# A change to a kernel

A Trainium2 kernel in Tile for eight cores. Each change is traced through the code before it is run; then its result is given, and at the end why.

## The inputs

From the reference program:

~~~python
kernel_name = 'mk_xattn_seq_d1_seqx_r2_ba63a2'
~~~

The reference program's inputs, by name, type and shape, before any split over the cores:

~~~text
x: bfloat16 [16, 512, 512]
ctx_1024: bfloat16 [16, 77, 512]
mask_BxS_ff1: bfloat16 [16, 512]
L0_xattn_Wq: bfloat16 [512, 512]
L0_xattn_bq: bfloat16 [512]
L0_xattn_Wk: bfloat16 [512, 512]
L0_xattn_bk: bfloat16 [512]
L0_xattn_Wv: bfloat16 [512, 512]
L0_xattn_bv: bfloat16 [512]
L0_xattn_Wg: bfloat16 [1024, 512]
L0_xattn_bg: bfloat16 [512]
~~~

## The kernel

This version passes the check below.

~~~python
import concourse.bass as bass
from concourse import libnrt, mybir
from concourse.libnrt import PhysicalAddress, get_dma_mask_from_physical
from concourse.masks import make_identity
BF = mybir.dt.bfloat16
F32 = mybir.dt.float32
ALU = mybir.AluOpType
AF = mybir.ActivationFunctionType
AX = mybir.AxisListType
ET = mybir.EngineType
CORES = 8
ARMS = 128
B = 2
D = 512
KC = 4
L = 77
ORDER = """
QB WT0 eQB eWT0 WT1 WT2 eWT1 eWT2 WT3 CT eWT3 eCT M1a M1b BI eM1a K0 eBI eM1b T00 eK0 T01 eT00.ACT K1 eT01.DVE
KW0 eK1 T10 eKW0 T11 eT10.DVE V0 eT11.ACT S0 eV0 X0 S1 E0 AC0 X1 eAC0 N0 VG0 E1 W0 N1 KW1 eVG0 eW0 GB0 A0 eKW1
G0 MK H0 W1 A1 th0 eW1 G1 y0 H1 o0 V1 th1 A2 G2 y1 o1 H2 eV1 A3 th2 G3 y2 H3 o2 T20 th3 T21 VG1 eT20.DVE
eT21.ACT y3 o3 S2 eVG1 AC1 X2 T30 eAC1 GB1 eT30.DVE E2 T31 eT31.DVE N2 S3 W2 X3 eW2 E3 A4 G4 N3 H4 A5 th4 G5
y4 H5 o4 W3 th5 eW3 y5 A6 G6 o5 H6 A7 th6 G7 y6 H7 o6 th7 y7 o7
"""
SL = 64
WARM = 5
J = 4
SCALE = 1.0 / float(D) ** 0.5
def input_shard_spec():
    every = ("core_a", "core_b", "hbm")
    return {
        "x": (every, None, None),
        "ctx_1024": (every, None, None),
        "mask_BxS_ff1": (every, None),
    }
def _phys_of_logical():
    return {libnrt.physical_to_logical_core_id(k, 0): k for k in range(ARMS)}
def kernel(tc, ins, outs):
    nc = tc.nc
    x, ctx, mask = ins["x"], ins["ctx_1024"], ins["mask_BxS_ff1"]
    wq, wk, wv, wg = (ins["L0_xattn_W" + n] for n in "qkvg")
    bq, bk, bv, bg = (ins["L0_xattn_b" + n] for n in "qkvg")
    out = outs[0]
    with (
        tc.tile_pool(name="sb", bufs=1) as sb,
        tc.tile_pool(name="wk", bufs=3) as wkp,
        tc.tile_pool(name="ps_t", bufs=2, space=bass.MemoryType.PSUM) as ps_t,
        tc.tile_pool(name="ps_m", bufs=2, space=bass.MemoryType.PSUM) as ps_m,
        tc.tile_pool(name="ps_g", bufs=2, space=bass.MemoryType.PSUM) as ps_g,
        tc.tile_pool(name="ps_a", bufs=2, space=bass.MemoryType.PSUM) as ps_a,
        tc.manual_schedule(engines={ET.PE, ET.DVE, ET.Activation, ET.SP}),
    ):
        m1 = sb.tile([128, CORES, 5 * SL], BF, name="m1")
        big = sb.tile([128, CORES, B * J * D], BF, name="big")
        ctx_s = sb.tile([L, B, D], BF, name="ctx_s")
        wk_s = sb.tile([128, KC, D], BF, name="wk_s")
        wq_s = sb.tile([128, KC, D], BF, name="wq_s")
        wv_s = sb.tile([128, KC, D], BF, name="wv_s")
        wg1_s = sb.tile([128, KC, SL], BF, name="wg1_s")
        wg2_s = sb.tile([128, KC, D], BF, name="wg2_s")
        x_s = sb.tile([128, B, J, D], BF, name="x_s")
        bq_row = sb.tile([KC, 128], BF, name="bq_row")
        brow = sb.tile([2 * KC, 128], BF, name="brow")
        bg_s = sb.tile([128, SL], BF, name="bg_s")
        msk = sb.tile([128, B, J], BF, name="msk")
        mskf = sb.tile([128, B, J], F32, name="mskf")
        ident = sb.tile([128, 128], BF, name="ident")
        zero = sb.tile([128, D], BF, name="zero")
        act0 = sb.tile([128, 1], F32, name="act0")
        mean = sb.tile([128, 128], BF, name="mean")
        nc.vector.memset(zero[:], 0.0)
        nc.vector.memset(mean[:], 1.0 / 128)
        make_identity(nc, ident[:])
        rows = lambda w: w.rearrange("(k p) d -> p k d", p=128)
        xr = x.rearrange("b (p j) d -> p b j d", j=J)
        wgr = rows(wg)
        wqr = rows(wq)
        by_chunk = lambda b_: b_.rearrange("(c p) -> c p", p=128)
        nc.sync.dma_start(out=wq_s[:, :, :256], in_=wqr[:, :, :256])
        nc.sync.dma_start(out=bq_row[:], in_=by_chunk(bq))
        nc.sync.dma_start(out=wq_s[:, :, 256:], in_=wqr[:, :, 256:])
        nc.sync.dma_start(out=ctx_s[:], in_=ctx.rearrange("b k d -> k b d"))
        nc.sync.dma_start(out=wk_s[:], in_=rows(wk))
        nc.sync.dma_start(out=x_s[:, 0], in_=xr[:, 0])
        nc.sync.dma_start(out=wv_s[:], in_=rows(wv))
        nc.sync.dma_start(out=wg2_s[:], in_=wgr[:, KC:])
        late = [
            nc.sync.dma_start(out=x_s[:, 1], in_=xr[:, 1]),
            nc.sync.dma_start(out=msk[:], in_=mask.rearrange("b (p j) -> p b j", j=J)),
        ]
        pid = nc.scalar.partition_id()
        nc.scalar.dma_start(out=wg1_s[:], in_=wgr[:, :KC, bass.ds(pid * SL, SL)])
        nc.scalar.dma_start(out=bg_s[:], in_=bg[bass.ds(pid * SL, SL)].unsqueeze(0).to_broadcast([128, SL]))
        nc.scalar.dma_start(out=brow[:KC, :], in_=by_chunk(bk))
        nc.scalar.dma_start(out=brow[KC:, :], in_=by_chunk(bv))
        nc.scalar.activation(act0[:], zero[:, :1], AF.Exp)
        for _ in range(WARM):
            pw = ps_a.tile([128, D], F32, tag="a")
            nc.tensor.matmul(pw[:], lhsT=zero[:, :128], rhs=zero[:], start=True, stop=True)
        wqT = sb.tile([128, KC, D], BF, name="wqT")
        pay = sb.tile([128, 5 * SL], BF, name="pay")
        ctxT = sb.tile([128, KC, B * L], BF, name="ctxT")
        bcol = sb.tile([128, 2 * KC], F32, name="bcol")
        bqb = sb.tile([128, KC, 128], BF, name="bqb")
        kpT = [sb.tile([128, KC, L], BF, name=f"kpT{b}") for b in range(B)]
        vpT = [sb.tile([128, KC, L], BF, name=f"vpT{b}") for b in range(B)]
        ks = [sb.tile([128, 5, L], BF, name=f"ks{b}") for b in range(B)]
        vh = [sb.tile([L, D], BF, name=f"vh{b}") for b in range(B)]
        vga = [sb.tile([L, D], BF, name=f"vga{b}") for b in range(B)]
        vg = [sb.tile([L, D], BF, name=f"vg{b}") for b in range(B)]
        xT = [sb.tile([128, KC, 256], BF, name=f"xT{p}") for p in range(4)]
        wT = [sb.tile([L, 2, 128], BF, name=f"wT{p}") for p in range(4)]
        mx, ex, sm, soft, ths, ys = {}, {}, {}, {}, {}, {}
        pt = {}
        step = {}
        def define(f):
            step[f.__name__] = f
        def copy(eng, out, in_):
            (nc.scalar.copy if eng == "ACT" else nc.vector.tensor_copy)(out, in_)
        @define
        def WT(ec):
            p = pt["WT", ec] = ps_t.tile([128, KC, 128], BF, tag="t", name=f"WT{ec}")
            for cc in range(KC):
                nc.tensor.transpose(p[:, cc, :], wq_s[:, cc, ec * 128 : (ec + 1) * 128], ident[:])
        @define
        def eWT(ec):
            nc.vector.tensor_copy(wqT[:, ec, :], pt["WT", ec][:].rearrange("p k c -> p (k c)"))
        @define
        def QB():
            p = pt["QB"] = ps_t.tile([128, KC], BF, tag="t", name="QB")
            nc.tensor.transpose(p[:], bq_row[:], ident[:KC, :KC])
        @define
        def eQB():
            nc.vector.tensor_copy(bqb[:], pt["QB"][:].unsqueeze(2).to_broadcast([128, KC, 128]))
        @define
        def BI():
            p = pt["BI"] = ps_t.tile([128, 2 * KC], BF, tag="t", name="BI")
            nc.tensor.transpose(p[:], brow[:], ident[: 2 * KC, : 2 * KC])
        @define
        def eBI():
            nc.vector.tensor_scalar(bcol[:, :KC], pt["BI"][:, :KC], SCALE, None, op0=ALU.mult)
            nc.vector.tensor_copy(bcol[:, KC:], pt["BI"][:, KC:])
        @define
        def CT():
            p = pt["CT"] = ps_t.tile([128, KC, B, L + 1], BF, tag="t", name="CT")
            for kc in range(KC):
                for b in range(B):
                    nc.tensor.transpose(p[:, kc, b, :L], ctx_s[:, b, kc * 128 : (kc + 1) * 128], ident[:L, :L])
        @define
        def eCT():
            nc.vector.tensor_copy(ctxT[:].rearrange("p k (b l) -> p k b l", b=B), pt["CT"][:, :, :, :L])
        @define
        def M1a():
            p = pt["M1"] = ps_m.tile([128, 5, SL], F32, tag="m", name="M1")
            for cc in range(KC):
                for ec in range(KC):
                    nc.tensor.matmul(
                        p[:, cc, :], lhsT=wqT[:, ec, cc * 128 : (cc + 1) * 128], rhs=wg1_s[:, ec, :],
                        start=ec == 0, stop=ec == KC - 1,
                    )
        @define
        def M1b():
            for ec in range(KC):
                nc.tensor.matmul(
                    pt["M1"][:, KC, :], lhsT=bqb[:, ec, :], rhs=wg1_s[:, ec, :], start=ec == 0, stop=ec == KC - 1
                )
        @define
        def eM1a():
            nc.scalar.copy(pay[:, : KC * SL], pt["M1"][:, :KC, :].rearrange("p k c -> p (k c)"))
        @define
        def eM1b():
            made = nc.vector.tensor_tensor(pay[:, KC * SL :], pt["M1"][:, KC, :], bg_s[:], op=ALU.add)
            for load in late:
                tc.add_manual_dep(
                    load.ins, made.ins.name,
                    mybir.DependencyInfo(mybir.DependencyClass.Sync, mybir.DependencyReason.DATA),
                    reason="the exchange goes first",
                )
            cc.remote_dma_broadcast_einops(m1[:], pay[:], remote_sem=cc.sems[-1], repeat="R p f -> S p R f")
            cc.wait_inc(cc.sems[-1], 16, acquire=[m1[:]])
        def along_keys(w, b, name):
            p = pt[name, b] = ps_m.tile([128, KC, L], F32, tag="m", name=f"{name}{b}")
            for dc in range(KC):
                for kc in range(KC):
                    nc.tensor.matmul(
                        p[:, dc, :], lhsT=w[:, kc, dc * 128 : (dc + 1) * 128], rhs=ctxT[:, kc, b * L : (b + 1) * L],
                        start=kc == 0, stop=kc == KC - 1,
                    )
        @define
        def K(b):
            along_keys(wk_s, b, "K")
        @define
        def eK(b):
            nc.vector.scalar_tensor_tensor(
                kpT[b][:], pt["K", b][:], SCALE, bcol[:, :KC].unsqueeze(2).to_broadcast([128, KC, L]),
                op0=ALU.mult, op1=ALU.add,
            )
        @define
        def KW(b):
            p = pt["KW", b] = ps_m.tile([128, 5, L], F32, tag="m", name=f"KW{b}")
            for cc_ in range(5):
                for ec in range(KC):
                    lhsT = wqT[:, ec, cc_ * 128 : (cc_ + 1) * 128] if cc_ < KC else bqb[:, ec, :]
                    nc.tensor.matmul(
                        p[:, cc_, :], lhsT=lhsT, rhs=kpT[b][:, ec, :], start=ec == 0, stop=ec == KC - 1
                    )
        @define
        def eKW(b):
            nc.scalar.copy(ks[b][:], pt["KW", b][:])
        @define
        def T(p, h):
            b, j = divmod(2 * p + h, J)
            q = pt["T", p, h] = ps_t.tile([128, KC, 128], BF, tag="t", name=f"T{p}{h}")
            for kc in range(KC):
                nc.tensor.transpose(q[:, kc, :], x_s[:, b, j, kc * 128 : (kc + 1) * 128], ident[:])
        @define
        def eT(p, h, eng):
            copy(eng, xT[p][:, :, h * 128 : (h + 1) * 128], pt["T", p, h][:])
        @define
        def S(p):
            sc = pt["S", p] = ps_m.tile([128, 2, L], F32, tag="m", name=f"S{p}")
            for h in range(2):
                for kc in range(KC):
                    nc.tensor.matmul(
                        sc[:, h, :], lhsT=xT[p][:, kc, h * 128 : (h + 1) * 128], rhs=ks[p // 2][:, kc, :],
                        start=kc == 0, stop=False,
                    )
                nc.tensor.matmul(sc[:, h, :], lhsT=mean[:], rhs=ks[p // 2][:, KC, :], start=False, stop=True)
        @define
        def X(p):
            mx[p] = sb.tile([128, 2], F32, name=f"mx{p}")
            nc.vector.reduce_max(mx[p][:], pt["S", p][:], axis=AX.X, negate=True)
        @define
        def E(p):
            ex[p] = sb.tile([128, 2, L], F32, name=f"e{p}")
            sm[p] = sb.tile([128, 2], F32, name=f"sm{p}")
            for h in range(2):
                nc.scalar.activation(
                    ex[p][:, h, :], pt["S", p][:, h, :], AF.Exp, bias=mx[p][:, h : h + 1],
                    accum_out=sm[p][:, h : h + 1],
                )
        @define
        def N(p):
            nc.vector.reciprocal(sm[p][:], sm[p][:])
            soft[p] = sb.tile([128, 2, L], BF, name=f"w{p}")
            nc.vector.tensor_tensor(
                soft[p][:], ex[p][:], sm[p][:].unsqueeze(2).to_broadcast([128, 2, L]), op=ALU.mult
            )
        @define
        def W(p):
            q = pt["W", p] = ps_t.tile([L, 2, 128], BF, tag="t", name=f"W{p}")
            for h in range(2):
                nc.tensor.transpose(q[:, h, :], soft[p][:, h, :], ident[:])
        @define
        def eW(p):
            nc.vector.tensor_copy(wT[p][:], pt["W", p][:])
        @define
        def V(b):
            along_keys(wv_s, b, "V")
        @define
        def eV(b):
            nc.vector.tensor_tensor(
                vpT[b][:], pt["V", b][:], bcol[:, KC:].unsqueeze(2).to_broadcast([128, KC, L]), op=ALU.add
            )
        @define
        def AC(b):
            q = pt["AC", b] = ps_t.tile([L, KC, 128], BF, tag="t", name=f"AC{b}")
            for kc in range(KC):
                nc.tensor.transpose(q[:, kc, :], vpT[b][:, kc, :], ident[:])
        @define
        def eAC(b):
            nc.scalar.mul(vh[b][:], pt["AC", b][:].rearrange("l k c -> l (k c)"), 0.5)
        @define
        def VG(b):
            q = pt["VG", b] = ps_m.tile([L, D], F32, tag="m", name=f"VG{b}")
            for kc in range(KC):
                nc.tensor.matmul(q[:], lhsT=vpT[b][:, kc, :], rhs=wg2_s[:, kc, :], start=kc == 0, stop=kc == KC - 1)
        @define
        def eVG(b):
            nc.scalar.copy(vga[b][:], pt["VG", b][:])
        @define
        def GB(b):
            nc.vector.tensor_tensor(
                vg[b][:].rearrange("l (r c) -> l r c", c=SL), vga[b][:].rearrange("l (r c) -> l r c", c=SL),
                m1[:L, :, KC * SL :], op=ALU.add,
            )
        @define
        def MK():
            nc.vector.tensor_copy(mskf[:], msk[:])
        @define
        def A(t):
            p, h = divmod(t, 2)
            q = pt["A", t] = ps_a.tile([128, D], F32, tag="a", name=f"A{t}")
            nc.tensor.matmul(q[:], lhsT=wT[p][:, h, :], rhs=vh[t // J][:], start=True, stop=True)
        @define
        def G(t):
            p, h = divmod(t, 2)
            q = pt["G", t] = ps_g.tile([128, D], F32, tag="g", name=f"G{t}")
            for kc in range(KC):
                nc.tensor.matmul(
                    q[:].rearrange("p (r c) -> p r c", c=SL), lhsT=xT[p][:, kc, h * 128 : (h + 1) * 128],
                    rhs=m1[:, :, kc * SL : (kc + 1) * SL], start=kc == 0, stop=False,
                )
        @define
        def H(t):
            p, h = divmod(t, 2)
            nc.tensor.matmul(pt["G", t][:], lhsT=wT[p][:, h, :], rhs=vg[t // J][:], start=False, stop=True)
        @define
        def th(t):
            ths[t] = wkp.tile([128, D], BF, tag="th", name=f"th{t}")
            nc.scalar.activation(ths[t][:], pt["G", t][:], AF.Tanh, scale=0.5)
        @define
        def y(t):
            ys[t] = wkp.tile([128, D], BF, tag="y", name=f"y{t}")
            nc.vector.scalar_tensor_tensor(ys[t][:], ths[t][:], 1.0, pt["A", t][:], op0=ALU.add, op1=ALU.mult)
        @define
        def o(t):
            b, j = divmod(t, J)
            nc.vector.scalar_tensor_tensor(
                pieces[t][:], ys[t][:], mskf[:, b, j : j + 1], x_s[:, b, j, :], op0=ALU.mult, op1=ALU.add
            )
        pieces = [sb.tile([128, D], BF, name=f"o{t}") for t in range(8)]
        NP = len(pieces)
        with tc.collective(
            replica_groups=[list(range(CORES))], shared_outs=[m1[:], big[:]], sems=1 + (CORES - 1) * NP
        ) as cc:
            for name in ORDER.split():
                name, *eng = name.split(".")
                what = name if name in step else name.rstrip("0123456789")
                step[what](*map(int, name[len(what) :]), *eng)
            first = [t * D for t in range(NP)]
            dst = out.rearrange("(r b) (p j) d -> r p b j d", b=B, j=J)
            dst_p = out.rearrange("(r b) (p j) d -> p r b j d", b=B, j=J)
            phys = _phys_of_logical()
            order = ((1,), (4, 5), (2, 3), (6, 7))
            sem = lambda r, k: cc.sems[(r - 1) * NP + k]
            for arm in tc.SwitchCoreId([ET.Pool, ET.SP], n=ARMS):
                me = int(arm) % ARMS
                rank = arm.logical % CORES
                base = arm.logical - rank
                root = phys[base]
                if rank:
                    pa = PhysicalAddress.from_phys(root)
                    for k, pc in enumerate(pieces):
                        cc.remote_dma(
                            big[:, rank, first[k] : first[k] + D], pc[:],
                            remote_sem=sem(rank, k), pid=pa.pnc, routing_id=pa.rid,
                            dma_engine_mask=get_dma_mask_from_physical(me, root),
                        )
                else:
                    cc.wait_entry_barrier(synchronizes=[big[:]])
                    for k in range(NP):
                        b, j = divmod(k, J)
                        nc.sync.dma_start(out=dst[0][:, b, j, :], in_=pieces[k][:])
                        for rs in order:
                            for r in rs:
                                mask_r = get_dma_mask_from_physical(phys[base + r], root)
                                cc.wait_inc(
                                    sem(r, k), mask_r.bit_count(), acquire=[big[:, r, first[k] : first[k] + D]]
                                )
                            nc.sync.dma_start(
                                out=dst_p[:, rs[0] : rs[-1] + 1, b, j, :],
                                in_=big[:, rs[0] : rs[-1] + 1, first[k] : first[k] + D],
                            )
~~~

## The check

Each version is built for the chip and then run in the instruction-level simulator with its race detector on. The run must end, and the outputs must be finite and agree with the reference within bounds. A version can fail by a data race, a semaphore race, a deadlock, NaN or inf, wrong values, a read of memory that it has not written, or a refusal by the build. The simulator fills memory that was never written with NaN and refuses most reads of bytes that still belong to an earlier tile. Tile gives a tile its slot at its first write; tiles of one tag take their slots in the order in which the code first writes them, while other ready work may be reordered; a deadlock over slots is found when the kernel is built.

## Change 1, to the kernel above

~~~diff
--- before.py
+++ after.py
@@ -15,14 +15,13 @@
 KC = 4
 L = 77
 ORDER = """
-QB WT0 eQB eWT0 WT1 WT2 eWT1 eWT2 WT3 CT eWT3 eCT M1a M1b BI eM1a K0 eBI eM1b T00 eK0 T01 eT00.ACT K1 eT01.DVE
-KW0 eK1 T10 eKW0 T11 eT10.DVE V0 eT11.ACT S0 eV0 X0 S1 E0 AC0 X1 eAC0 N0 VG0 E1 W0 N1 KW1 eVG0 eW0 GB0 A0 eKW1
-G0 MK H0 W1 A1 th0 eW1 G1 y0 H1 o0 V1 th1 A2 G2 y1 o1 H2 eV1 A3 th2 G3 y2 H3 o2 T20 th3 T21 VG1 eT20.DVE
-eT21.ACT y3 o3 S2 eVG1 AC1 X2 T30 eAC1 GB1 eT30.DVE E2 T31 eT31.DVE N2 S3 W2 X3 eW2 E3 A4 G4 N3 H4 A5 th4 G5
-y4 H5 o4 W3 th5 eW3 y5 A6 G6 o5 H6 A7 th6 G7 y6 H7 o6 th7 y7 o7
+Z9 Z6 QB BI eBI eQB Z5 CT0 eCT0 Z9 Z1 WT0 WT1 K0 eWT0 eWT1 WT3 WT2 eWT3 eWT2 T00 eK0 M1a eT00.ACT M1b KW0 eM1a
+eM1b T01 eKW0 V0 eT01.DVE S0 eV0 X0 AC0 VG0 E0 eAC0 N0 G0 MK eVG0 W0 eW0 T11 H0 eT11.DVE A0 th0 T10 G1
+eT10.DVE y0 T31 o0 T20 S1 eT20.ACT eT31.DVE A1 X1 H1 CT1 E1 G2 eCT1 th1 N1 V1 y1 H2 o1 K1 th2 W1 G3 eK1 eW1
+eV1 A2 H3 y2 KW1 th3 o2 A3 eKW1 T21 y3 AC1 eT21.ACT VG1 o3 eAC1 S2 eVG1 G4 X2 E2 G5 N2 H5 W2 H4 eW2 T30 th4 A4
+eT30.DVE A5 th5 y4 S3 G6 o4 X3 y5 G7 E3 o5 H7 N3 H6 th6 W3 eW3 th7 A7 A6 y6 o6 y7 o7
 """
 SL = 64
-WARM = 5
 J = 4
 SCALE = 1.0 / float(D) ** 0.5
 def input_shard_spec():
@@ -75,27 +74,26 @@
         wgr = rows(wg)
         wqr = rows(wq)
         by_chunk = lambda b_: b_.rearrange("(c p) -> c p", p=128)
+        nc.sync.dma_start(out=ctx_s[:, 0], in_=ctx[0])
+        nc.sync.dma_start(out=wk_s[:], in_=rows(wk))
         nc.sync.dma_start(out=wq_s[:, :, :256], in_=wqr[:, :, :256])
-        nc.sync.dma_start(out=bq_row[:], in_=by_chunk(bq))
         nc.sync.dma_start(out=wq_s[:, :, 256:], in_=wqr[:, :, 256:])
-        nc.sync.dma_start(out=ctx_s[:], in_=ctx.rearrange("b k d -> k b d"))
-        nc.sync.dma_start(out=wk_s[:], in_=rows(wk))
-        nc.sync.dma_start(out=x_s[:, 0], in_=xr[:, 0])
+        nc.sync.dma_start(out=x_s[:, 0, :2], in_=xr[:, 0, :2])
         nc.sync.dma_start(out=wv_s[:], in_=rows(wv))
         nc.sync.dma_start(out=wg2_s[:], in_=wgr[:, KC:])
         late = [
+            nc.sync.dma_start(out=msk[:], in_=mask.rearrange("b (p j) -> p b j", j=J)),
+            nc.sync.dma_start(out=x_s[:, 0, 2:], in_=xr[:, 0, 2:]),
+            nc.sync.dma_start(out=ctx_s[:, 1], in_=ctx[1]),
             nc.sync.dma_start(out=x_s[:, 1], in_=xr[:, 1]),
-            nc.sync.dma_start(out=msk[:], in_=mask.rearrange("b (p j) -> p b j", j=J)),
         ]
+        nc.scalar.dma_start(out=brow[:KC, :], in_=by_chunk(bk))
+        nc.scalar.dma_start(out=bq_row[:], in_=by_chunk(bq))
+        nc.scalar.dma_start(out=brow[KC:, :], in_=by_chunk(bv))
         pid = nc.scalar.partition_id()
         nc.scalar.dma_start(out=wg1_s[:], in_=wgr[:, :KC, bass.ds(pid * SL, SL)])
         nc.scalar.dma_start(out=bg_s[:], in_=bg[bass.ds(pid * SL, SL)].unsqueeze(0).to_broadcast([128, SL]))
-        nc.scalar.dma_start(out=brow[:KC, :], in_=by_chunk(bk))
-        nc.scalar.dma_start(out=brow[KC:, :], in_=by_chunk(bv))
         nc.scalar.activation(act0[:], zero[:, :1], AF.Exp)
-        for _ in range(WARM):
-            pw = ps_a.tile([128, D], F32, tag="a")
-            nc.tensor.matmul(pw[:], lhsT=zero[:, :128], rhs=zero[:], start=True, stop=True)
         wqT = sb.tile([128, KC, D], BF, name="wqT")
         pay = sb.tile([128, 5 * SL], BF, name="pay")
         ctxT = sb.tile([128, KC, B * L], BF, name="ctxT")
@@ -105,7 +103,6 @@
         vpT = [sb.tile([128, KC, L], BF, name=f"vpT{b}") for b in range(B)]
         ks = [sb.tile([128, 5, L], BF, name=f"ks{b}") for b in range(B)]
         vh = [sb.tile([L, D], BF, name=f"vh{b}") for b in range(B)]
-        vga = [sb.tile([L, D], BF, name=f"vga{b}") for b in range(B)]
         vg = [sb.tile([L, D], BF, name=f"vg{b}") for b in range(B)]
         xT = [sb.tile([128, KC, 256], BF, name=f"xT{p}") for p in range(4)]
         wT = [sb.tile([L, 2, 128], BF, name=f"wT{p}") for p in range(4)]
@@ -140,14 +137,18 @@
             nc.vector.tensor_scalar(bcol[:, :KC], pt["BI"][:, :KC], SCALE, None, op0=ALU.mult)
             nc.vector.tensor_copy(bcol[:, KC:], pt["BI"][:, KC:])
         @define
-        def CT():
-            p = pt["CT"] = ps_t.tile([128, KC, B, L + 1], BF, tag="t", name="CT")
-            for kc in range(KC):
-                for b in range(B):
-                    nc.tensor.transpose(p[:, kc, b, :L], ctx_s[:, b, kc * 128 : (kc + 1) * 128], ident[:L, :L])
-        @define
-        def eCT():
-            nc.vector.tensor_copy(ctxT[:].rearrange("p k (b l) -> p k b l", b=B), pt["CT"][:, :, :, :L])
+        def CT(b):
+            p = pt["CT", b] = ps_t.tile([128, KC, L + 1], BF, tag="t", name=f"CT{b}")
+            for kc in range(KC):
+                nc.tensor.transpose(p[:, kc, :L], ctx_s[:, b, kc * 128 : (kc + 1) * 128], ident[:L, :L])
+        @define
+        def eCT(b):
+            nc.vector.tensor_copy(ctxT[:, :, b * L : (b + 1) * L], pt["CT", b][:, :, :L])
+        @define
+        def Z(n):
+            for _ in range(n):
+                q = ps_a.tile([128, D], F32, tag="a")
+                nc.tensor.matmul(q[:, :128], lhsT=zero[:, :128], rhs=zero[:, :128], start=True, stop=True)
         @define
         def M1a():
             p = pt["M1"] = ps_m.tile([128, 5, SL], F32, tag="m", name="M1")
@@ -276,11 +277,8 @@
                 nc.tensor.matmul(q[:], lhsT=vpT[b][:, kc, :], rhs=wg2_s[:, kc, :], start=kc == 0, stop=kc == KC - 1)
         @define
         def eVG(b):
-            nc.scalar.copy(vga[b][:], pt["VG", b][:])
-        @define
-        def GB(b):
             nc.vector.tensor_tensor(
-                vg[b][:].rearrange("l (r c) -> l r c", c=SL), vga[b][:].rearrange("l (r c) -> l r c", c=SL),
+                vg[b][:].rearrange("l (r c) -> l r c", c=SL), pt["VG", b][:].rearrange("l (r c) -> l r c", c=SL),
                 m1[:L, :, KC * SL :], op=ALU.add,
             )
         @define
~~~

### Trace

1. The diff, hunk by hunk.
 - `ORDER` is rewritten. This alters the issue order on PE, DVE and ACT under `tc.manual_schedule`, and so the first-write order in tags `t`, `m`, `g`, `a`, `th`, `y`. `WARM` goes.
 - Input loads: `ctx_s` is split by batch, `x_s[:, 0]` is split into j 0..1 and j 2..3, and `late` grows to four loads. `brow` and `bq_row` move to the front of the scalar queue. The five warm matmuls in tag `a` go.
 - The `vga` tiles go.
 - `CT`/`eCT` take a batch argument (tag `t`, shape [128, 4, 78] bf16). The new `Z(n)` writes tag `a`.
 - `eVG` becomes a DVE add from PSUM `VG` and SBUF `m1`. `GB` goes.

2. Do the new names parse? `Z9` is not a key, so `rstrip` gives `Z` and the call is `Z(9)`. `CT0` gives `CT(0)`, and `T31` gives `T(3, 1)`. `M1a` is a key itself. `GB` no longer appears in `ORDER`. All names resolve.

3. Loads. `CT(0)` reads `ctx_s[:, 0]` from the first sync load, and `CT(1)` reads the late load of `ctx[1]`. Each lands as [77, 512], which fits `[L, D]`. `T(0,0)` and `T(0,1)` read j 0 and 1 of batch 0, the early part; `T(1,1)` and `T(1,0)` read j 3 and 2, the late part. `BI` reads `brow` rows 0..3 and 4..7, both loaded. `bq_row` is loaded before `QB` needs it. Every byte has a writer traced earlier.

4. Can the late loads make a cycle? They depend on `made` in `eM1b`. That needs `M1b`, hence `bqb`, `wg1_s` and `bg_s`; ahead of it on DVE are `eBI eQB eCT0 eWT0 eWT1 eWT3 eWT2 eK0`, which use `brow`, `bq_row`, `ctx_s[:, 0]`, `wq_s` and `wk_s`. None is in `late`. On SP the late loads stand after all the early ones. No cycle.

5. Tag `t`, two slots. First writes: QB, BI, CT0, WT0, WT1, WT3, WT2, T00, T01, AC0, W0, T11, T10, T31, T20, CT1, W1, T21, AC1, W2, T30, W3. CT0 waits for `eBI` or `eQB`, both traced before it. WT3 waits for `eWT0`, WT2 for `eWT1`, and T00 for `eWT3`. In the middle, T11 waits for `eAC0`, which stands on ACT after `E0` and ahead of `th0`. CT1 waits for `eT31` or `eT20`. At the end, T30 waits for `eAC1` and W3 for `eW2`. Each release precedes its taker in `ORDER`, so the slots turn.

6. Tag `m`, two slots: K0, M1, KW0, V0, S0, VG0, S1, V1, K1, KW1, VG1, S2, S3. KW0 waits for `eK0`; V0 waits for `eM1a` and `eM1b`; S1 waits for `X0` and `E0`; K1 waits for `X1` and `E1`; KW1 waits for `eV1`/`eK1`; S3 waits for `eVG1`. All are named earlier. Sizes: `KW` is 5 × 77 × 4 = 1540 bytes and `M1` is 5 × 64 × 4 = 1280, each within a 2048-byte bank.

7. Tags `g` and `a`. G2 waits for `th0` and G3 for `th1`; G6 waits for `th4` and G7 for `th5`. Swapping H5 before H4 touches different tiles. In `a`, the Z tiles have no reader and are written by PE alone; A7 and A6 wait for `y4` and `y5`, named before them. No slot is held for ever by this order.

8. The new `eVG`: one PSUM input, the other `m1[:L, :, 256:]` in SBUF, output bf16 in SBUF. The Trainium skill's PSUM page permits at most one PSUM tensor input for a VectorE instruction, and here there is exactly one. `m1` is acquired in `eM1b`, traced before. `vg[0]` is written before `H0`, and `vg[1]` by `eVG1` before `H5`. The operand is legal.

9. Reads of the remaining SBUF tiles, by order. `S0` needs `eT00`, `eT01` and `eKW0`: all before. `S1` needs `eT11` and `eT10`: before. `S2` needs `eT20`, `eT21` and `eKW1`: before. `S3` needs `eT30` and `eT31`: before. `A0` and `A1` follow `eW0`; `A2` and `A3` follow `eW1`; `A4` and `A5` follow `eW2`; `A7` and `A6` follow `eW3`.

10. Does every `H` also follow its `eW`? The read is `lhsT=wT[p][:, h, :]` with `p, h = divmod(t, 2)`, and the only writer is `nc.vector.tensor_copy(wT[p][:], pt["W", p][:])` in `eW`.
 - t = 0: `W0 eW0 T11 H0`, so it is written. t = 1: `H1` comes later still, so it is written.
 - t = 2, p = 1: `V1 y1 H2 o1 K1 th2 W1 G3 eK1 eW1`. `H2` is traced before `W1` and before `eW1`, the first write of `wT[1]`.
 - t = 3: `eV1 A2 H3` follows `eW1`, so it is written.
 - t = 4 and 5, p = 2: `N2 H5 W2 H4 eW2`. Both read `wT[2]` before `eW2`.
 - t = 6 and 7, p = 3: `H7 N3 H6 th6 W3 eW3`. Both read `wT[3]` before `eW3`.
 In the old order `eW1` stood before `H2`, `eW2` before `H4`, and `eW3` before `H6`.

11. Might a dependency turn the read round to wait for `eW1`? Dependencies follow the traced access history, so a read traced before the write becomes at most a write-after-read edge, and `eW1` waits for `H2`. PE is manually scheduled, so `H2` also stays ahead of `W1` in the queue. Nothing else writes `wT[1]`; it is a `bufs=1` tile with its own name, so no earlier contents exist under it. The tile has not even taken its slot, since a slot comes with the first write. The read is of memory never written, on every schedule.

12. Forecast. Slots, loads and the PSUM add hold. The certain fault is `H2` using `wT[1]` ahead of its only writer, repeated at `H5`, `H4`, `H7` and `H6`. The unwritten bytes are NaN in the simulator, and would pass through `th2` and `y2` to the output if the read were let through. The read itself comes before any such result, so the first failure expected is the read of unwritten memory. NaN is the second possibility.

Verdict before the run: it reads memory that it has not written, or goes out of bounds (chance of passing: 3 in 100).

### Result

The version read memory that it had not written, or went out of bounds.

~~~text
concourse.bass_interp.WorkerFailure: Worker process crashed during simulation: 1 (exit code 1), 2 (exit code 1), 3 (exit code 1), 4 (exit code 1), 5 (exit code 1), 6 (exit code 1), 7 (exit code 1), 8 (exit code 1)
Worker 1 raised RuntimeError: Attempt to read data for sbuf tensor wT1_177 (id: 44) accessed memory that's uninitialized
(The other workers' errors are in this exception's `raised`, and on stderr.)
~~~

## Trying a fix

Step 10 already found this: `wT1_177` is its `wT[1]`, which `H2` reads as `lhsT` before `eW1`; `H5`, `H4`, `H7` and `H6` repeat the slip. `ORDER` must put each H after its eW, and `th2` after `H2`.

~~~diff
--- before.py
+++ after.py
@@ -18,7 +18,7 @@
 Z9 Z6 QB BI eBI eQB Z5 CT0 eCT0 Z9 Z1 WT0 WT1 K0 eWT0 eWT1 WT3 WT2 eWT3 eWT2 T00 eK0 M1a eT00.ACT M1b KW0 eM1a
 eM1b T01 eKW0 V0 eT01.DVE S0 eV0 X0 AC0 VG0 E0 eAC0 N0 G0 MK eVG0 W0 eW0 T11 H0 eT11.DVE A0 th0 T10 G1
-eT10.DVE y0 T31 o0 T20 S1 eT20.ACT eT31.DVE A1 X1 H1 CT1 E1 G2 eCT1 th1 N1 V1 y1 H2 o1 K1 th2 W1 G3 eK1 eW1
-eV1 A2 H3 y2 KW1 th3 o2 A3 eKW1 T21 y3 AC1 eT21.ACT VG1 o3 eAC1 S2 eVG1 G4 X2 E2 G5 N2 H5 W2 H4 eW2 T30 th4 A4
-eT30.DVE A5 th5 y4 S3 G6 o4 X3 y5 G7 E3 o5 H7 N3 H6 th6 W3 eW3 th7 A7 A6 y6 o6 y7 o7
+eT10.DVE y0 T31 o0 T20 S1 eT20.ACT eT31.DVE A1 X1 H1 CT1 E1 G2 eCT1 th1 N1 V1 y1 o1 K1 W1 G3 eK1 eW1 H2 th2
+eV1 A2 H3 y2 KW1 th3 o2 A3 eKW1 T21 y3 AC1 eT21.ACT VG1 o3 eAC1 S2 eVG1 G4 X2 E2 G5 N2 W2 eW2 H5 H4 T30 th4 A4
+eT30.DVE A5 th5 y4 S3 G6 o4 X3 y5 G7 E3 o5 N3 W3 eW3 H7 H6 th6 th7 A7 A6 y6 o6 y7 o7
 """
 SL = 64
~~~

Every H now follows its eW, and every th follows its H. The slots still turn: G3 needs only `th1`, G4 follows `th2`, W2 follows `eT21`, and W3 follows `eW2`. The first-write order in every tag is unchanged, and no tile is added. The remaining risk is a fault behind the first one, in the split loads or in the PSUM add of `eVG`; recounting their writers and readers shows none. Chance of passing: 93 in 100.

The patched version passed the check.

The run confirms that with `H2`, `H5`, `H4`, `H7` and `H6` behind their `eW` steps the check passes; the patched version was not run on a chip. The patch cures the fault. It gives up the early places of those five, of `th2` and of `th6`: PE now has no step between `W2` and `H5`, or between `W3` and `H7`, to issue while the copy is made. The three `ORDER` rows were tested together, none alone.

## Why change 1 failed

A matmul's read of a tile that its own core fills needs a write of the same bytes traced before it. The rule comes from the check, which fails a read of memory that the version has not written. A dependency does not supply the missing order: it follows the trace, so a write traced later can at most wait for the read. Before the change the hand-written `ORDER` alone put these writes ahead of the reads in the trace.

No chip was run: there the code would make `H2` multiply whatever bytes lie in that SBUF tile and add the product into `G2`, hence `th2`, `y2` and the output.

The trace in hindsight. The forecast was right. Step 10 decided it, by setting each `H(t)` beside the `eW` that writes its `wT[p]`. Step 11 closed the one way out, a dependency that would make the read wait for a later write. One detail of step 1 is false: the first-write order changes only in tags `t`, `m` and `a`, since `G0` to `G7`, `th0` to `th7` and `y0` to `y7` are first written in the same order before and after the change; nothing turned on it. The result settles the doubt of step 12 between a refused read and NaN: the read is refused first. The patched version has none of the five early reads, and it keeps the PSUM add of `eVG` that step 8 judged legal.

To carry over. When a hand-written issue order is permuted under a manual schedule, list for each step the tiles it reads and find the step that first writes each; here every `H` had to follow its own `eW`, as every `A` did.
